# A change to a kernel

A Trainium2 kernel in raw Bass. Each change is traced through the code before it is run; then its result is given, and at the end why.

## The inputs

From the reference program:

~~~python
kernel_name = 'mk_flamingo_gated_d4_seqx_r4_f0add8'
~~~

The reference program's inputs, by name, type and shape:

~~~text
x: float32 [8, 256, 256]
ctx_768: float32 [8, 77, 192]
mask_BxS_bf1: bool [8, 256]
mask_BxS2_bf1: bool [8, 77]
g_xattn: float32 [4]
g_ffn: float32 [4]
L0_xattn_Wq: float32 [256, 128]
L0_xattn_Wk: float32 [192, 128]
L0_xattn_Wv: float32 [192, 256]
L0_xattn_W_film_in: float32 [256, 512]
L0_xattn_b_film_in: float32 [512]
L0_xattn_W_film_out: float32 [256, 512]
L0_xattn_b_film_out: float32 [512]
L0_xattn_g_norm_in: float32 [256]
L0_xattn_b_norm_in: float32 [256]
L0_xattn_g_norm_out: float32 [256]
L0_xattn_b_norm_out: float32 [256]
L0_xattn_g_ffn: float32 [256]
L0_xattn_b_ffn: float32 [256]
L0_xattn_W1: float32 [256, 1024]
L0_xattn_b1: float32 [1024]
L0_xattn_W2: float32 [1024, 256]
L0_xattn_b2: float32 [256]
L0_xattn_log_dt: float32 [256]
L0_xattn_A_re: float32 [256, 64]
L0_xattn_A_im: float32 [256, 64]
L0_xattn_C_re: float32 [256, 64]
L0_xattn_C_im: float32 [256, 64]
L0_xattn_D_skip: float32 [256]
L0_xattn_mod_gate: float32 []
L0_ffn_w_router: float32 [256, 8]
L0_ffn_w1: float32 [8, 256, 1024]
L0_ffn_b1: float32 [8, 1024]
L0_ffn_w2: float32 [8, 1024, 256]
L0_ffn_b2: float32 [8, 256]
L1_xattn_w_q: float32 [256, 1024]
L1_xattn_w_k: float32 [192, 1024]
L1_xattn_w_v: float32 [192, 1024]
L1_xattn_w_out: float32 [1024, 256]
L1_xattn_b_out: float32 [256]
L1_ffn_W1: float32 [8, 256, 1024]
L1_ffn_b1: float32 [8, 1024]
L1_ffn_W2: float32 [8, 1024, 256]
L1_ffn_b2: float32 [8, 256]
L1_ffn_Wr: float32 [256, 8]
L1_ffn_br: float32 [8]
L2_xattn_Wq: float32 [256, 1024]
L2_xattn_Wk: float32 [192, 1024]
L2_xattn_Wv: float32 [192, 1024]
L2_xattn_Wout: float32 [1024, 256]
L2_xattn_bout: float32 [256]
L2_ffn_router_w: float32 [8, 256]
L2_ffn_gate_w: float32 [8, 704, 256]
L2_ffn_up_w: float32 [8, 704, 256]
L2_ffn_down_w: float32 [8, 256, 704]
L3_xattn_Wq: float32 [256, 512]
L3_xattn_Wk: float32 [192, 512]
L3_xattn_Wv: float32 [192, 512]
L3_xattn_Wo: float32 [512, 256]
L3_xattn_bo: float32 [256]
L3_ffn_Wg: float32 [16, 256]
L3_ffn_We_gate: float32 [16, 128, 256]
L3_ffn_We_up: float32 [16, 128, 256]
L3_ffn_We_down: float32 [16, 256, 128]
L3_ffn_Ws_gate: float32 [512, 256]
L3_ffn_Ws_up: float32 [512, 256]
L3_ffn_Ws_down: float32 [256, 512]
L3_ffn_Wsg: float32 [1, 256]
~~~

## The kernel

This version passes the check below. Parts that the changes do not touch are left out, as marked.

~~~python
import math
from contextlib import ExitStack
import concourse.bass as bass
from concourse import mybir
F32 = mybir.dt.float32
F16 = mybir.dt.float16
U32 = mybir.dt.uint32
U8 = mybir.dt.uint8
ALU = mybir.AluOpType
ACT = mybir.ActivationFunctionType
X = mybir.AxisListType.X
P = 128
B, S, D = 8, 256, 256
# ... lines 14 to 26 left out
SIN_SCALE = -6.2831850
# ... lines 28 to 38 left out
C_TRI, C_IOTA, C_K16, C_MASK, C_PH, C_PHR, C_REV, C_SPARE, NCST = 128, 256, 272, 288, 296, 300, 304, 432, 464
# ... lines 40 to 45 left out
def build(nc, a, out):
    ctx = ExitStack()
    with ctx:
# ... lines 49 to 69 left out
        cst = sb("consts", [P, NCST])
        ident, iota = cst[:, 0:P], cst[:, C_IOTA:C_IOTA + 16]
# ... lines 72 to 81 left out
        dsk = sb("skip", [P, D // 8])
# ... lines 83 to 86 left out
        arena = sb("arena", [P, ARENA])
        ps = ctx.enter_context(nc.psum_tensor("ps", [P, 8, 512], F32))
# ... lines 89 to 94 left out
        class Area:
            def __init__(self, at=0):
                self.at = at
            def f32(self, *dims):
# ... lines 99 to 102 left out
                return shaped(v, dims)
            def f16(self, *dims):
# ... lines 105 to 108 left out
                return shaped(v, dims)
        def shaped(v, dims):
            if len(dims) == 1:
                return v
            names = "abcde"[:len(dims)]
            return v.rearrange(f"p ({' '.join(names)}) -> p {' '.join(names)}",
                               **{n: d for n, d in zip(names, dims)})
        s_const = sem("const_loaded")
        s_x = sem("x_loaded")
        s_ang = sem("angles_ready")
        s_dft = sem("waves_ready")
# ... lines 120 to 130 left out
        s_end = [sem(f"stage_end_{e}") for e in ("pe", "act", "dve")]
# ... lines 132 to 141 left out
        def barrier(eng, me, stage):
            eng.drain().then_inc(s_end[me], 1)
            for s in s_end:
# ... lines 145 to 151 left out
        def bcast(v, n):
            return v.unsqueeze(1).to_broadcast([v.shape[0], n, v.shape[1]])
# ... lines 154 to 160 left out
        class Norm:
# ... lines 162 to 202 left out
            def act_stats(self, ts=slice(0, NT)):
                act.activation(sm[:, 7, 0:1], eps_t[:], ACT.Sqrt)
                act.wait_ge(self.var, self.rv + 1)
                act.activation(sm[:, 3, ts], sm[:, 2, ts], ACT.Sqrt, bias=eps_t[:, 0:1]).then_inc(self.std, 1)
# ... lines 207 to 218 left out
            def dve_tiles(self):
                if self.affine:
                    dve.wait_ge(kg.s_t, 2)
                    dve.tensor_copy(sm[:, 6, 0:2 * KD], ps[:, 7, 0::P])
                    dve.drain().then_inc(kg.s_k, 1)
# ... lines 224 to 231 left out
            def pe_tiles(self):
                if self.affine:
# ... lines 234 to 236 left out
                    m.then_inc(kg.s_t, 1)
# ... lines 238 to 252 left out
            def act_hi(self, p):
                act.wait_ge(self.full, self.rt + p + 1)
                if self.affine:
                    for c in range(KD):
                        m = act.activation(self.halves(p, 0)[:, c, :], self.bank(p)[:, c, :], ACT.Identity,
                                           scale=self.affine[0][:, c:c + 1], bias=self.affine[1][:, c:c + 1])
                else:
                    m = act.activation(self.halves(p, 0), self.bank(p), ACT.Copy)
                m.then_inc(self.hi, 1)
            def act_tiles(self):
                act.wait_ge(self.var, self.rv + 2)
                if self.affine:
                    act.wait_ge(kg.s_k, 9)
                for p in range(self.PAIRS):
                    t = 2 * p + 1
                    act.activation(self.keep[:, t, :], self.src[:, t, :], ACT.Identity, scale=rstd[:, t:t + 1],
                                   bias=sm[:, 5, t:t + 1]).then_inc(self.xa, 1)
# ... lines 270 to 302 left out
        class Route:
            def __init__(self, name, layer):
# ... lines 305 to 334 left out
                self.nt, self.base, self.cum = (ar.f32(ne) for _ in range(3))
# ... lines 336 to 341 left out
                self.cp88 = shaped(self.cmp.rearrange("p a b -> p (a b)")[:, 0:ne * ne], (ne, ne))
# ... lines 343 to 352 left out
            def owners(self, at, n, cum):
                nth = iota16[0:1, 0:n].unsqueeze(2).to_broadcast([1, n, self.ne])
                dve.tensor_tensor(self.cmp[0:1, at:at + n], bcast(cum[0:1], n), nth, ALU.is_le)
            def places(self, pos):
# ... lines 357 to 361 left out
                dve.scalar_tensor_tensor(self.bs, self.bq, -2.0, self.base, ALU.mult, ALU.add)
# ... lines 363 to 385 left out
            def tiles(self):
# ... lines 387 to 392 left out
                if layer == 1:
                    dve.tensor_reduce(den[:, 1:2], total, X, ALU.add)
# ... lines 395 to 408 left out
                dve.tensor_reduce(self.base, self.c88, X, ALU.add)
                dve.tensor_reduce(self.bp, self.cp88, X, ALU.add)
                dve.drain()
                dve.tensor_tensor(self.cum, self.base, self.nt, ALU.add)
                self.places(pos)
                dve.tensor_tensor(self.pr, self.oh, self.pos2.unsqueeze(2).to_broadcast([P, NT, 2, ne]), ALU.mult)
                dve.drain()
                dve.tensor_reduce(tef, self.cmp[0:1], X, ALU.add)
                dve.tensor_reduce(self.slot, self.pr, X, ALU.add)
# ... lines 418 to 441 left out
                for c in range(4):
                    n = slice(8 * c, 8 * c + 8)
                    hi, lo = (v[:, 4 * c:4 * c + 4, :].rearrange("p t k -> p (t k)").unsqueeze(2)
                              for v in (self.thi, self.tlo))
                    dve.tensor_tensor(self.oh_hi[:, n, :], bcast(iota16[:, 0:cols], 8),
                                      hi.to_broadcast([P, 8, cols]), ALU.is_equal)
                    dve.tensor_tensor(self.oh_lo[:, n, :], bcast(iota16[:], 8), lo.to_broadcast([P, 8, P]), ALU.is_equal)
                    dve.drain().then_inc(self.s_oh, 1)
            def lists(self):
                ne, cols = self.ne, self.cols_
                ids, w = ps[:, 6, 0:cols], wgt[:, :, 0:ne].unsqueeze(2).to_broadcast([P, NT, 2, ne])
                dve.tensor_tensor(self.oh, self.oh, w, ALU.mult)
                dve.drain()
                dve.tensor_reduce(self.w2, self.oh, X, ALU.add)
# ... lines 456 to 464 left out
                spare_rows = cst[:, C_TOK + NT:C_TOK + NT + 2]
# ... lines 466 to 477 left out
                for h, to in enumerate((self.oh_tok, self.oh_hi)):
                    wv = self.wh[:, h].rearrange("p t k -> p (t k)").unsqueeze(2).to_broadcast([P, 2 * NT, GATHERS])
# ... lines 480 to 492 left out
            def pe_part(self):
# ... lines 494 to 496 left out
                for t in range(NT - 1):
                    rest = NT - 1 - t
                    src = self.h[:, t:t + 1, 0:ne].to_broadcast([P, rest, ne])
# ... lines 500 to 518 left out
            def act_part(self):
                act.wait_ge(self.arg, self.layer + 1)
                act.activation(self.e[:, :, 0:self.E], self.e[:, :, 0:self.E], ACT.Exp).then_inc(self.ex, 1)
                for t in range(NT):
                    if t % 4 == 0:
                        act.wait_ge(self.s_oh, 4 * self.layer + t // 4 + 1)
                    m = act.activation(self.oh_tok[:, 2 * t:2 * t + 2, :], self.oh_hi[:, 2 * t:2 * t + 2, :], ACT.Copy,
                                       scale=tok1[:, t:t + 1])
                    if t % 4 == 3:
                        m.then_inc(self.s_tk, 1)
            def dve_part(self):
# ... lines 530 to 541 left out
                m1 = self.mx[:, :, 0:1].to_broadcast([P, NT, ne])
                m2 = self.mx[:, :, 1:2].to_broadcast([P, NT, ne])
# ... lines 544 to 555 left out
                else:
                    io = bcast(iota[:, 0:ne], NT)
                    dve.tensor_tensor(s, io, self.ixf[:, :, 0:1].to_broadcast([P, NT, ne]), ALU.is_equal)
                    dve.tensor_tensor(t2, io, self.ixf[:, :, 1:2].to_broadcast([P, NT, ne]), ALU.is_equal)
# ... lines 560 to 563 left out
                dve.tensor_tensor(self.oh, iota[:, 0:ne].unsqueeze(1).unsqueeze(1).to_broadcast([P, NT, 2, ne]),
                                  self.ixf[:].unsqueeze(3).to_broadcast([P, NT, 2, ne]), ALU.is_equal)
                if layer == 3:
                    dve.tensor_tensor(self.less, bcast(iota, 16), iota.unsqueeze(2).to_broadcast([P, 16, 16]), ALU.is_lt)
# ... lines 568 to 570 left out
                if layer == 2:
                    dve.tensor_reduce(den, e[:, :, 0:ne], X, ALU.add)
# ... lines 573 to 575 left out
                if layer != 2:
                    dve.tensor_reduce(den, s, X, ALU.add)
# ... lines 578 to 582 left out
                dve.tensor_tensor(wgt[:, :, 0:ne], s, den.unsqueeze(2).to_broadcast([P, NT, ne]), ALU.mult)
# ... lines 584 to 602 left out
        class Ffn:
# ... lines 604 to 668 left out
            def pe_part(self, span=(0, NCH)):
# ... lines 670 to 680 left out
                def unit_up(i0, off, c, j):
                    n = self.unit(i0, off, c, j)
                    m = self.cols[j]
                    bk = self.bank(j)
                    pe.wait_ge(self.s_h, n + 1)
                    for g in range(2 if self.gated else 1):
                        for k in range(KD):
                            last = mm3(ps[0:m, bk + g, :],
# ... lines 689 to 691 left out
                def unit_down(i0, off, c, j):
# ... lines 693 to 697 left out
                    first = self.each or j == 0
                    final = self.each or j == self.nh - 1
                    if first:
                        pe.wait_ge(self.s_yfree, (n - self.units if self.each else step) + 1)
                    for q in range(Q):
# ... lines 703 to 706 left out
                        if first and self.b2_row is not None:
                            b2 = ex.bias2(off) if ex else b2m[:, 0, :]
                            pe.matmul(o, ones[0:33, :], b2, start=True, stop=False)
                        last = mm3(o, lambda h: self.hh[0:m, r, h, q * P:(q + 1) * P],
                                   lambda h: down(off, h, m, j),
                                   first and self.b2_row is None, final)
# ... lines 713 to 724 left out
            def act_part(self, span=(0, NCH), ahead=nothing):
                def unit_up(i0, off, c, j):
                    n = self.unit(i0, off, c, j)
                    m, r, bk = self.cols[j], j % self.R, self.bank(j)
# ... lines 729 to 732 left out
                    if self.bias1 is not None:
                        kw["bias"] = self.experts.bias1(off, j) if self.experts else b1c[:, self.bias1 + j:self.bias1 + j + 1]
                    to = self.hf[0:m, r, :] if self.gated else ps[0:m, bk, :]
                    act.activation(to, ps[0:m, bk, :], self.fn, scale=INV, **kw)\
# ... lines 737 to 739 left out
                    act.activation(self.hh[0:m, r, 0, :], ps[0:m, bk + 1 if self.gated else bk, :], ACT.Copy)\
                        .then_inc(self.s_hhi, 1)
                self.schedule(act.Fori, unit_up, nothing, nothing, nothing, span)
            def dve_part(self, span=(0, NCH), behind=nothing, beside=nothing):
                def unit_up(i0, off, c, j):
                    n = self.unit(i0, off, c, j)
                    m, r, bk = self.cols[j], j % self.R, self.bank(j)
                    hf = ps[0:m, bk + 1 if self.gated else bk, :]
# ... lines 748 to 772 left out
        class Sorted:
            R, CR, LAG = 4, 4, 3
            def __init__(self, name, cols, act_fn, gated, route, before=None):
# ... lines 776 to 791 left out
                if before is None:
# ... lines 793 to 804 left out
                    self.s_st = [sem(name + f"_rows_added_{c}") for c in range(2)]
# ... lines 806 to 808 left out
                else:
# ... lines 810 to 812 left out
                    self.s_st, self.s_yf = before.s_st, before.s_yf
# ... lines 814 to 864 left out
            def added(self, eng):
                for t in (NTILE - 1, NTILE - 2):
                    eng.wait_ge(self.s_st[t % 2], self.moved(t))
            def sp_part(self, sp, hook):
                sp.wait_ge(s_end[2], self.norm.stage)
# ... lines 870 to 949 left out
        class SortedACT:
            def __init__(self, F):
                self.F, self.slot_weights = F, nothing
            def turn(self, t):
                F, n = self.F, KD * self.F.rows(t)
                act.wait_ge(F.s_tf, F.tiles + t + 1)
                act.activation(F.xe[:, t % 2, 0, 0:n], ps[:, 6 + t % 2, 0:n], ACT.Copy).then_inc(F.s_th, 1)
            def up(self, t, j):
# ... lines 958 to 960 left out
                if F.gated:
                    act.activation(F.hf[0:m, r, 0:w], F.up_out(t, j, 0), F.fn, scale=INV).then_inc(F.s_act, 1)
                    act.wait_ge(F.s_upfree, n - F.units + 1)
                else:
                    act.activation(F.up_out(t, j, 0), F.up_out(t, j, 0), F.fn, scale=INV, bias=F.bias1(t % 2, j))\
                        .then_inc(F.s_act, 1)
                    act.wait_ge(F.s_act, n + 1)
                act.activation(F.hh[0:m, r, 0, 0:w], F.up_out(t, j, 1 if F.gated else 0), ACT.Copy).then_inc(F.s_hhi, 1)
# ... lines 969 to 995 left out
        class SortedPool:
# ... lines 997 to 1024 left out
            def add(self, t):
# ... lines 1026 to 1031 left out
                else:
                    pool.wait_ge(F.s_st[1 - k], F.moved(t - 1))
                    pool.memset(spare[:, 62:63], 0.0).then_inc(F.s_yf, 1)
                for q, n in enumerate(tile_columns(t)):
                    pool.indirect_dma_start(xacc, bass.IndirectOffsetOnAxis(ap=F.route.to[:, n:n + 1], axis=0),
                                            F.ysb[:, k, q * D:(q + 1) * D], None, compute_op=ALU.add)\
                        .then_inc(F.s_st[k], 16)
# ... lines 1039 to 1042 left out
        class Sparse:
            R, LAG = 4, 2
            def __init__(self, route, prev, other, shared):
# ... lines 1046 to 1060 left out
                self.s_rows = prev.s_in + prev.s_st
# ... lines 1062 to 1079 left out
            def sp_part(self, sp):
# ... lines 1081 to 1088 left out
                first = 0
                for i, (s_, n) in enumerate(self.loads):
                    e = sp.value_load(self.route.te[0:1, n:n + 1], min_val=0, max_val=15)
                    if i >= 8:
                        before = self.loads[i - 8][0]
                        for old in range(first, before):
                            self.store(sp, old)
                        first = before
# ... lines 1097 to 1099 left out
                for s_ in range(first, STEPS3):
# ... lines 1101 to 1182 left out
            def act_turn(self, s_):
# ... lines 1184 to 1186 left out
                act.activation(self.xe[:, s_ % 2, 0, :], ps[:, 6 + s_ % 2, :], ACT.Copy).then_inc(self.s_th, 1)
            def act_up(self, s_):
# ... lines 1189 to 1191 left out
                act.activation(self.hf[:, r, :], ps[:, r, 0:2 * P], ACT.Silu, scale=INV).then_inc(self.s_act, 1)
                act.wait_ge(self.s_upfree, self.F0 + s_ + 1)
                act.wait_ge(self.s_hfree, self.U0 + s_ + 1 - self.R)
                act.activation(self.hh[:, r, 0, :], ps[:, r, 2 * P:4 * P], ACT.Copy).then_inc(self.s_hhi, 1)
            def act_y(self, s_):
# ... lines 1197 to 1200 left out
                act.activation(self.ysb[:, r].rearrange("p k d -> p (k d)"), ps[:, 4 + r, :], ACT.Copy).then_inc(self.s_y, 1)
# ... lines 1202 to 1224 left out
        class Attn:
            def __init__(self, name, jobq, jobk, inner, dh, layer, merged, before=None):
# ... lines 1227 to 1231 left out
                self.scale = dh ** -0.5
# ... lines 1233 to 1303 left out
            def plan(self):
                G_ = self.G
                if self.merged:
                    self.first = [("kv", 0, e) for e in range(2 * self.NC + 10)]
                else:
                    self.first = [("k", 0, e) for e in range(self.NC // 4)] + \
                                 [("v", 0, e) for e in range(self.inner // 512)]
                self.first += [("q", 0, e) for e in range(self.NC // 2)]
                self.lead = [e for e in self.first if e[0] != "q" and (e[0] != "kv" or e[2] < 2 * self.NC)]
# ... lines 1313 to 1324 left out
                for k, b, g in self.first + [e for x_ in bodies for e in x_] + self.tail:
# ... lines 1326 to 1334 left out
            def walk(self, fori, eng):
                on_act = isinstance(eng, AttnACT)
                bodies, tail = (self.bodies_act, self.tail_act) if on_act else (self.bodies, self.tail)
                for e in self.first[len(self.lead):]:
# ... lines 1339 to 1376 left out
            def kv_entries(self, i):
                r = []
                if self.merged:
                    for c in range(self.NC):
                        for half in range(2):
                            n0 = half * (GA // 2)
                            def fill(bk, c=c, n0=n0):
                                for k in range(KC):
                                    m = mm3(ps[:, bk, 0:GA // 2], lambda h: self.wk(h, k, c),
                                            lambda h: ctxs[:, h, k, n0:n0 + GA // 2], k == 0, k == KC - 1)
                                return m
                            r.append((fill, [(lambda bk: ps[:, bk, 0:GA // 2],
                                              lambda h, c=c, n0=n0: self.k[:, h, c, n0:n0 + GA // 2], 0.5 * INV)]))
                    for kc, rows in enumerate(self.kc):
                        for half in range(2):
                            def fill(bk, kc=kc, rows=rows, half=half):
                                for k in range(KC):
                                    m = mm3(ps[0:rows, bk, :], lambda h: ctxs[:, h, k, kc * P:kc * P + rows],
                                            lambda h: self.wv(h, k, half * 512, 512), k == 0, k == KC - 1)
                                return m
                            r.append((fill, [(lambda bk, rows=rows: ps[0:rows, bk, :],
# ... lines 1398 to 1400 left out
                for c0 in range(0, self.NC, 4):
                    def fill(bk, c0=c0):
                        for c in range(4):
                            for k in range(KC):
                                m = mm3(ps[:, bk, c * G:(c + 1) * G], lambda h: self.wk(h, k, c0 + c),
# ... lines 1406 to 1408 left out
                    for b in range(self.hpc):
                        r0 = b * self.dh
                        dr.append((lambda bk, r0=r0: ps[r0:r0 + self.dh, bk, 0:4 * G].rearrange("p (c g) -> p c g", c=4),
                                   lambda h, r0=r0, b=b, c0=c0: self.k[r0:r0 + self.dh, h, c0:c0 + 4, b * G:(b + 1) * G], INV))
                    r.append((fill, dr))
                for half in range(self.inner // 512):
                    def fill(bk, half=half):
                        for k in range(KC):
                            m = mm3(ps[0:G, bk, :], lambda h: ctxs[:, h, k, bass.ds(i * G, G)],
                                    lambda h: self.wv(h, k, half * 512, 512), k == 0, k == KC - 1)
                        return m
                    r.append((fill, [(lambda bk: ps[0:G, bk, :],
                                      lambda h, half=half: self.v[0:G, h, half * 512:(half + 1) * 512], INV)]))
                return r
            def q_entries(self, i):
                r = []
                for c0 in range(0, self.NC, 2):
                    def fill(bk, c0=c0):
                        for c in range(2):
                            for k in range(KD):
                                m = mm3(ps[:, bk, c * S:(c + 1) * S], lambda h: self.wq(h, k, c0 + c),
                                        lambda h: xT[:, h, k, bass.ds(i * S, S)], k == 0, k == KD - 1)
                        return m
                    r.append((fill, [(lambda bk: ps[:, bk, :],
                                      lambda h, c0=c0: self.q[:, h, c0:c0 + 2, :].rearrange("p c n -> p (c n)"),
                                      (-3.0 if self.merged else -1.0) * self.scale * INV)]))
                return r
        class AttnPE:
# ... lines 1437 to 1484 left out
            def pv(self, g, bk, k):
                A = self.A
                if A.merged:
                    at = 0 if k == "pvhalf" else S
                    for kc in range(5):
                        rows = A.kc[kc]
                        m = mm3(ps[:, bk, at:at + S], lambda h: A.v[0:rows, h, kc, g * P:(g + 1) * P],
                                lambda h: A.pT[0:rows, g % 2, h, kc, :], kc == 0, kc == 4)
                else:
                    for c in range(2):
                        for b in range(2):
                            hd = 2 * c + b
                            col = (4 * g + hd) * A.dh
                            m = mm3(ps[b * 64:(b + 1) * 64, bk, c * S:(c + 1) * S],
# ... lines 1499 to 1501 left out
        class AttnACT:
            def __init__(self, A):
                self.A = A
            def event(self, k, b, g, i):
                A = self.A
                T, U, r = b * A.G + g + i * A.G, b * A.G + g, g % 2
                if k in ("kv", "k", "v", "q", "pv"):
                    key = (k, b, g)
                    act.wait_ge(A.s_pf, A.u(key, i) + 1)
                    for view, dst, scale in A.entry(k, b, g, i)[1] if k != "pv" else [A.odrain(g)]:
                        m = act.activation(dst(0), view(A.bank(key)), ACT.Copy, scale=scale)
                    m.then_inc(A.s_ph, 1)
                elif k == "scores":
                    for t in range(2):
                        act.wait_ge(A.s_ar, 2 * T + t + 1)
                        if A.merged:
                            act.activation(A.pr[:, r, t, :].rearrange("p (a n) -> p a n", a=2),
                                           ps[:, 2 * t:2 * t + 2, 0:GA // 2], ACT.Exp,
                                           scale=-1.0, bias=A.mx[:, r, t, 0:1],
                                           accum_out=A.sm[:, r, t, 0:1])
                            act.drain().then_inc(A.s_ex, 1)
                        else:
                            for h in range(4):
                                m = act.activation(A.pr[:, r, t, h, :], ps[:, 2 * r + t, h * G:(h + 1) * G], ACT.Exp,
                                                   scale=-1.0, bias=A.mx[:, r, t, h:h + 1])
                            m.then_inc(A.s_ex, 1)
                elif k == "norm":
# ... lines 1529 to 1531 left out
                    if A.merged:
                        for t in range(2):
                            act.activation(A.hl[:, r, t, 0, 0:GA], A.pr[:, r, t, :], ACT.Copy, scale=A.sm[:, r, t, 1:2])\
                                .then_inc(A.s_hi, 1)
                    else:
                        act.activation(A.heads(r, 0), A.pr[:, r, :, :, :], ACT.Copy).then_inc(A.s_hi, 2)
        class AttnDVE:
            def __init__(self, A):
                self.A = A
            def event(self, k, b, g, i):
                A = self.A
                T, r = b * A.G + g + i * A.G, g % 2
                if k in ("kv", "k", "v", "q", "pv"):
                    key = (k, b, g)
                    dve.wait_ge(A.s_ph, A.high[key] + A.sh * i + 1)
                    for view, dst, scale in A.entry(k, b, g, i)[1] if k != "pv" else [A.odrain(g)]:
                        m = dve.scalar_tensor_tensor(dst(1), view(A.bank(key)), scale, dst(0), ALU.mult, ALU.subtract)
# ... lines 1549 to 1572 left out
            def maxima(self, T, g, r):
                A = self.A
                for t in range(2):
# ... lines 1576 to 1579 left out
                    else:
                        src = ps[:, 2 * r + t, 0:4 * G].rearrange("p (h k) -> p h k", h=4)
                        dve.tensor_reduce(A.mx[:, r, t, :], src, X, ALU.min).then_inc(A.s_ar, 1)
            def norm(self, T, r):
# ... lines 1584 to 1587 left out
                else:
                    dve.tensor_reduce(A.sm[:, r, :, :], A.pr[:, r, :, :, :], X, ALU.add)
# ... lines 1590 to 1592 left out
                    dve.tensor_tensor(A.pr[:, r].rearrange("p t h k -> p (t h) k"), A.pr[:, r].rearrange("p t h k -> p (t h) k"),
                                      A.sm[:, r].rearrange("p t h -> p (t h)").unsqueeze(2).to_broadcast([P, 8, G]),
# ... lines 1595 to 1613 left out
        def odrain(A):
            def f(g):
                c0 = g - 1 if A.merged else 2 * g
                return (lambda bk: ps[:, bk, :],
# ... lines 1618 to 1649 left out
                A.walk(act.Fori, AttnACT(A))
                barrier(act, 1, stage)
            def dve_part():
                if not A.merged:
                    dve.memset(A.hl[:].rearrange("p r t h (c n) -> p (r t h c) n", n=P)[:, :, G:P], 0.0)
                else:
                    dve.memset(A.hl[:].rearrange("p r t h n -> p (r t h) n")[:, :, GA:5 * P], 0.0)
                dve.tensor_scalar(sm[:, 4, 0:1], tg[:, A.layer:A.layer + 1], INV, None, ALU.mult)
                dve.drain()
                A.walk(dve.Fori, AttnDVE(A))
                barrier(dve, 2, stage)
            prog["pe"].append(pe_part)
            prog["act"].append(act_part)
            prog["dve"].append(dve_part)
        def small(n):
            return xT[:].rearrange("p a b c -> p (a b c)")[:, 2 * D * n:2 * D * (n + 1)].bitcast(F32)
        ARE, AIM, CRE, CIM, LDT = (small(n) for n in range(5))
        DT, IMC, T1, T2, T3, DCR, DCI, RE, T4, T5, T6 = (small(n) for n in range(5, 16))
        class KGen:
            def __init__(self):
                ar = Area()
                self.y = ar.f32(D, 16)
                self.e1 = ar.f32(D, 16)
# ... lines 1673 to 1679 stand in the diff
                self.s_k = sem("kgen_sums_ready")
                self.s_st = sem("kgen_rows_ready")
                self.s_kd = sem("kernel_in_dram")
            ACTS = [("T1", "T1", "tanh", 1.0 / 16), ("T1", "T1", "tanh", 0.5), ("T2", "T2", "sin", 0),
                    ("T3", "T3", "sin", 0)]
            def act_part(self):
                n = [0]
                def step(dst, src, fn, **kw):
                    n[0] += 1
                    act.wait_ge(self.s_d, n[0])
                    act.activation(dst, src, fn, **kw)
                    act.drain().then_inc(self.s_a, 1)
                def times(dst, src, fn, k):
                    for a_ in range(16):
                        act.activation(dst[:, :, a_], src, fn, scale=float(a_ * k))
                    act.drain().then_inc(self.s_a, 1)
                act.wait_ge(s_const, N_CONST)
                act.activation(tg[:], sc[:, 0:8], ACT.Tanh)
                step(T1, LDT, ACT.Tanh, scale=1.0 / 16)
                step(T1, RE, ACT.Tanh, scale=0.5)
                step(T2, T2, ACT.Sin, scale=SIN_SCALE)
                step(T3, T3, ACT.Sin, scale=SIN_SCALE)
                times(self.y, IMC, ACT.Copy, 1)
                times(self.e2, IMC, ACT.Copy, 16)
                times(self.w, RE, ACT.Exp, 1)
                n[0] = 4
                step(self.v, self.v, ACT.Sin, scale=SIN_SCALE, bias=cst[:, C_PHR:C_PHR + 1])
                step(self.e1, self.e1, ACT.Sin, scale=SIN_SCALE, bias=cst[:, C_PHR + 1:C_PHR + 2])
# ... lines 1708 to 1718 stand in the diff
                def tt(o, a_, b_, op):
                    dve.tensor_tensor(o, a_, b_, op)
                    dve.drain()
                def ts(o, a_, s1, s2, op0, op1):
                    dve.tensor_scalar(o, a_, s1, s2, op0, op1) if s2 is not None else dve.tensor_scalar(o, a_, s1, None, op0)
                    dve.drain()
                def ask(count=1):
                    dve.drain().then_inc(self.s_d, count)
                    n[0] += count
                    dve.wait_ge(self.s_a, n[0])
                def wrap(dst, y, ph):
                    ts(dst, y, ph, ROUND, ALU.add, ALU.add)
                    dve.scalar_tensor_tensor(dst, dst, ROUND, y, ALU.subtract, ALU.subtract)
                    dve.drain()
                dve.wait_ge(s_const, N_CONST)
                ask()
                ts(T2, T1, -1.0, 1.0, ALU.mult, ALU.add)
                ts(T3, T1, 1.0, None, ALU.add, None)
                dve.reciprocal(T2, T2)
                dve.drain()
                tt(T2, T2, T3, ALU.mult)
                for _ in range(3):
                    tt(T2, T2, T2, ALU.mult)
# ... lines 1742 to 1780 left out
                tt(T6, CIM, T2, ALU.mult)
                tt(DCI, DCI, T6, ALU.add)
                def ready():
                    dve.drain().then_inc(self.s_d, 1)
                dve.wait_ge(self.s_a, 5)
                wrap(self.v, self.y, cst[:, C_PH:C_PH + 1])
                ready()
                dve.wait_ge(self.s_a, 6)
                wrap(self.e1, self.e2, cst[:, C_PH + 1:C_PH + 2])
                ready()
                wrap(self.y, self.e2, cst[:, C_PH + 2:C_PH + 3])
                ready()
                dve.wait_ge(self.s_a, 8)
                tt(self.v, self.v, self.w, ALU.mult)
                ready()
                dve.wait_ge(self.s_a, 9)
                tt(self.e1, self.e1, DCR.unsqueeze(2).to_broadcast([P, D, 16]), ALU.mult)
                dve.wait_ge(self.s_a, 10)
                tt(self.y, self.y, DCI.unsqueeze(2).to_broadcast([P, D, 16]), ALU.mult)
                tt(self.e1, self.e1, self.y, ALU.add)
                dve.wait_ge(self.s_a, 11)
                dve.tensor_tensor(self.e1, self.e1, self.w, ALU.mult)
                dve.drain().then_inc(self.s_t, 1)
# ... lines 1804 to 1819 stand in the diff
                for g in range(D // 8):
                    l = self.e1[:, 8 * g:8 * g + 8, :].rearrange("p d a -> p (d a)")
                    r = self.v[:, 8 * g:8 * g + 8, :].rearrange("p d a -> p (d a)")
                    m = pe.matmul(ps[:, g // 4, (g % 4) * P:(g % 4 + 1) * P], l, r, start=True, stop=True)
# ... lines 1824 to 1833 stand in the diff
        y = L0.f32(NT, D)
        rows = L0.f32(NROW)
        spec0 = L0.at
        spec = L0.f32(2, 2, B, D)
        f0s = L0.f32(NT, D)
        f0w = f0s.rearrange("p t d -> p (t d)")
# ... lines 1840 to 1846 stand in the diff
        stw = stg[:].rearrange("p a h n -> p (a h n)").bitcast(F32)
        base = stw[:, 3072:4096].rearrange("p (t c f) -> p t c f", t=2, c=2)
        khat = stw[:, 2048:3072].rearrange("p (t c d) -> p t c d", t=2, c=2)
        prod = stw[:, 0:2048].rearrange("p (n t b d) -> p n t b d", n=2, t=2, b=2)
        H0, DH0, KTOP = 4, 32, 32
        def row(n, w=D):
            return rows[:, n * D:n * D + w]
        class Attn0:
            def __init__(self):
                ar = Area(ystart)
                self.q = ar.f16(2, S)
                self.k = ar.f16(2, H0 * G)
                self.v = ar.f16(2, D)
                self.s = ar.f32(2, H0, G)
                self.w = ar.f32(2, H0, G)
                self.m1 = ar.f32(2, H0, 8)
                self.m2 = ar.f32(2, H0, 8)
                self.nm = ar.f32(2, H0)
                self.den = ar.f32(2, H0)
                self.am = ar.f32(2, G)
                self.amT = ar.f16(2, S)
                self.mb = ar.f32(B, G)
                self.e = ar.f32(2, H0, G)
# ... lines 1870 to 1882 left out
                self.s_kl = sem("s4_kernel_loaded")
# ... lines 1884 to 1900 left out
            def pe_kernel(self):
                pe.wait_ge(s_dft, 1)
# ... lines 1903 to 1908 left out
                for ft in range(2):
                    for c in range(2):
                        for lt in range(2):
                            m = pe.matmul(ps[:, 5 + ft, c * D:(c + 1) * D], base0[:, lt, c, ft * P:(ft + 1) * P], kt[:, lt, :],
# ... lines 1913 to 1915 left out
            def pe_step(self, i, prev, rounds, nxt):
# ... lines 1917 to 1945 left out
                if prev:
                    pe.wait_ge(self.s_lo, 3 * q + 2)
                    pe.wait_ge(s_pst, film_steps[0])
                    for t in range(2):
                        for bank, at in ((self.FIN[t], 256), (self.FOUT[t], 1280)):
                            r0 = 2 * D * (at == 1280)
                            pe.matmul(ps[:, bank, :], ones[0:33, :], frow[0:33, r0:r0 + 2 * D], start=True, stop=False)
                            for k in range(KD):
                                m = mm3(ps[:, bank, :], lambda h: xT[:, h, k, bass.ds((i - 1) * S + t * P, P)],
                                        self.w0(at + k * 2 * D, 2 * D), False, k == KD - 1)
                        m.then_inc(self.s_ff, 1)
                    pe.wait_ge(self.s_x, 2 * i)
                    for ft in range(2):
                        pe.wait_ge(self.s_uc, 2 * (i - 1) + ft + 1)
                        for c in range(2):
                            for t in range(2):
                                m = pe.matmul(ps[:, 7, c * D:(c + 1) * D], base[:, t, c, ft * P:(ft + 1) * P], xn[:, 2 * t],
                                              start=t == 0, stop=t == 1)
                        m.then_inc(self.s_r, 1)
            def kblocks(self, h):
                return [(self.k[DH0 * b:DH0 * (b + 1), h, b * G:(b + 1) * G], ps[DH0 * b:DH0 * (b + 1), 0, 0:G])
                        for b in range(H0)]
            def act_part(self):
                act.wait_ge(kg.s_kd, 128)
# ... lines 1970 to 1975 stand in the diff
                for ft in range(2):
                    act.wait_ge(self.s_kp, 2 + ft)
                    act.activation(khat[:, ft].rearrange("p c d -> p (c d)"), ps[:, 5 + ft, :], ACT.Copy, scale=1.0 / NF)\
                        .then_inc(self.s_ka, 1)
            def act_step(self, i, prev, rounds, nxt):
                q = i + 1
                act.wait_ge(self.s_f, 3 * q + 1)
                if prev:
                    act.activation(self.amT[0:G, 0, :], ps[0:G, 4, 0:S], ACT.Copy)
                    m = act.activation(self.v[0:G, 0, :], ps[0:G, 4, S:S + D], ACT.Copy, scale=INV)
                if nxt:
                    for o, v in self.kblocks(0):
                        act.activation(o, v, ACT.Copy, scale=INV)
                    m = act.activation(self.q[:, 0, :], ps[:, 0, P:P + S], ACT.Copy, scale=INV)
                m.then_inc(self.s_hi, 1 if prev else 2)
                if rounds:
                    act.wait_ge(self.s_arg, i + 1)
                    for t in range(2):
                        for h in range(H0):
                            m = act.activation(self.e[:, t, h, :], self.s[:, t, h, :], ACT.Exp,
                                               scale=DH0 ** -0.5, bias=self.nm[:, t, h:h + 1])
                    m.then_inc(self.s_ex, 1)
                if not prev:
                    return
                for t in range(2):
                    n = 2 * (i - 1) + t
                    act.activation(xn[:, 2 * t], xtext[:, n, :], ACT.Identity, scale=rstd[:, bass.ds(n, 1)],
                                   bias=sm[:, 5, bass.ds(n, 1)]).then_inc(self.s_n, 1)
                act.wait_ge(self.s_f, 3 * q + 2)
                settled(act)
                act.activation(xT[:, 0, :, bass.ds((i - 1) * S, S)], shaped(ps[:, 5, :], (KD, S)), ACT.Copy)\
                    .then_inc(self.s_hi, 1)
                for t in range(2):
# ... lines 2009 to 2011 left out
                    act.activation(f0s[:, n, :], ps[:, self.FOUT[t], 0:D], ACT.Copy, scale=INV).then_inc(self.s_fr, 1)
                for ft in range(2):
                    act.wait_ge(self.s_r, 2 * (i - 1) + ft + 1)
                    settled(act)
                    act.activation(spec[:, :, ft, bass.ds(i - 1, 1), :], shaped(ps[:, 7, :], (2, 1, D)), ACT.Copy)\
                        .then_inc(self.s_uc, 1)
            def dve_part(self):
                dve.tensor_tensor(iota16[:].rearrange("p (a b) -> p a b", b=16),
                                  cst[:, C_K16:C_K16 + 8].unsqueeze(2).to_broadcast([P, 8, 16]),
                                  bcast(iota, 8), ALU.add)
                dve.tensor_tensor(less[:], bcast(iota[:, 0:8], 8), iota[:, 0:8].unsqueeze(2).to_broadcast([P, 8, 8]), ALU.is_lt)
                dve.tensor_scalar(tok1[:], cst[:, C_TOK:C_TOK + NT], 1.0, None, ALU.add)
# ... lines 2024 to 2033 left out
            def dve_step(self, i, prev, rounds, nxt):
                q = i + 1
                if rounds:
                    dve.wait_ge(self.s_f, 3 * q)
                    for t in range(2):
                        dve.tensor_tensor(self.s[:, t], shaped(ps[:, 2 + t, 0:H0 * G], (H0, G)),
                                          self.mb[:, bass.ds(i, 1), :].to_broadcast([P, H0, G]), ALU.add)
# ... lines 2041 to 2055 left out
                if prev:
                    dve.wait_ge(self.s_hi, 2 * q + 2)
                    dve.tensor_tensor(xT[:, 1, :, bass.ds((i - 1) * S, S)], shaped(ps[:, 5, :], (KD, S)),
# ... lines 2059 to 2069 left out
                if rounds:
                    dve.drain()
                    dve.tensor_reduce(self.den[:], self.e[:], X, ALU.add)
# ... lines 2073 to 2075 left out
                    dve.tensor_tensor(self.den[:], self.den[:],
                                      tmk[:, bass.ds(2 * i, 2)].unsqueeze(2).to_broadcast([P, 2, H0]), ALU.mult)
                if rounds:
                    dve.drain()
                    dve.tensor_tensor(self.e[:], self.e[:], self.den[:].unsqueeze(3).to_broadcast([P, 2, H0, G]), ALU.mult)
                    dve.drain()
                    dve.tensor_reduce(self.am[:], self.e[:].rearrange("p t h g -> p t g h"), X, ALU.add)\
# ... lines 2083 to 2106 left out
        class Conv:
# ... lines 2108 to 2113 left out
            def kernel(self, c):
                return khat[:, :, c, :].unsqueeze(2).to_broadcast([P, 2, 2, D])
            def pe_part(self):
                for p in range(self.PAIRS):
                    pe.wait_ge(self.s_uv, p + 1)
                    for t in range(2):
                        for ft in range(2):
                            for c in range(2):
                                m = pe.matmul(ps[:, 2 * p + t, :], base[:, ft, c, t * P:(t + 1) * P],
# ... lines 2123 to 2143 left out
            def close(self, p):
                for t in range(2):
                    at = slice(4 * p + t, 4 * p + 4, 2)
                    dve.wait_ge(self.s_y, 2 * p + t + 1)
                    dve.tensor_tensor(y[:, at, :], shaped(ps[:, 2 * p + t, :], (2, D)), f0s[:, at, :], ALU.mult)
# ... lines 2149 to 2164 left out
        kg = KGen()
        prog["dve"].append(kg.dve_part)
        prog["act"].append(kg.act_part)
        prog["pe"].append(kg.pe_part)
# ... lines 2169 to 2290 left out
        e2 = Sorted("moe2", cols2, ACT.Silu, True, route(2), before=e0)
        experts(e2)
# ... lines 2293 to 2303 left out
        e3 = Sparse(r3, e2, e1, f3)
# ... lines 2305 to 2324 left out
        class Piece:
            def __init__(self, src, rows_, n, job=None, at=0, first=False, last=False, dram=None):
                self.src, self.rows, self.n, self.job, self.at = src, rows_, n, job, at
                self.first, self.last, self.dram = first, last, dram
# ... lines 2329 to 2333 left out
        def job_pieces(job, parts):
            r = []
            for n, (src, rows_, at) in enumerate(parts):
                w = src.shape[1]
                r.append(Piece(src, rows_, w, job=job, at=at, first=n == 0, last=n == len(parts) - 1).number)
# ... lines 2339 to 2369 left out
        STREAM += [a2, e2]
        HOOKS[e2] = job_pieces(J_X3, [(a["wx3"], P, 0), (a["wx3c"], CP, 2048)]) + job_pieces(J_SH, halves("ws3"))
# ... lines 2372 to 2375 left out
        STORES = {e0: STREAM[STREAM.index(e0) - 1], e1: BESIDE[a1][-1], e2: BESIDE[a2][-1], e3: BESIDE[a3][-1]}
# ... lines 2377 to 2390 left out
        def pool_piece(pool):
            def split(n):
                p = pieces[n]
                pool.wait_ge(s_raw[n % 2], 16 * (n // 2 + 1))
                if n in gates:
                    pool.wait_ge(s_end[2], gates[n])
                if p.first and p.job >= 2:
# ... lines 2398 to 2408 left out
                blocks = [(c, min(c + 1024, p.n)) for c in range(0, p.n, 1024)]
# ... lines 2410 to 2421 left out
                for c0, c1 in blocks:
# ... lines 2423 to 2425 left out
                for c0, c1 in blocks:
                    pool.tensor_copy(to[:, 0, at + c0:at + c1], raw[0:height, n % 2, c0:c1])
                pool.drain()
                for c0, c1 in blocks:
# ... lines 2430 to 2444 left out
        def _(sp):
            sp.dma_start(cst[:], a["cst"]).then_inc(s_const, 16)
# ... lines 2447 to 2452 left out
            sp.dma_start(dsk[0:P:16, :], a["dskip"]).then_inc(s_const, 16)
# ... lines 2454 to 2476 left out
            def kernel_rows():
                sp.wait_ge(kg.s_kd, 128)
# ... lines 2479 to 2508 left out
            for s in s_end:
# ... lines 2510 to 2512 left out
        def _(pool):
            start_carrier(pool)
            pool.memset(dsk[:], 0.0).then_inc(s_zero, 1)
# ... lines 2516 to 2521 left out
            pool.memset(frow[:], 0.0)
            pool.wait_ge(s_const, N_CONST)
            pool.tensor_copy(tri[:], cst[:, C_TRI:C_TRI + P])
            def angles():
                for k in range(16):
                    pool.tensor_scalar(odd[:, 16 * k:16 * k + 16], iota, 2.0, 32.0 * k + 1.0, ALU.mult, ALU.add)
                tok = cst[:, C_TOK:C_TOK + 2]
                pool.tensor_scalar(times_[:, 0:2], tok, 2.0 / (8 * NF), 1.0 / (8 * NF), ALU.mult, ALU.add)
                pool.tensor_scalar(times_[:, 2:4], tok, 1.0 / (4 * NF), 0.0, ALU.mult, ALU.add)
                pool.memset(quarter, -0.25 * SIN_SCALE)
                pool.drain()
                for n, table in enumerate((base, base0)):
                    for t in range(2):
                        pool.tensor_scalar(turns[:, t, :], odd, times_[:, 2 * n + t:2 * n + t + 1], 1.0, ALU.mult, ALU.mult)
                    pool.drain()
                    for c in range(2):
                        pool.tensor_scalar(table[:, :, c, :], turns, 0.25 * (1 - c), ROUND, ALU.add, ALU.add)
                    pool.drain()
                    for c in range(2):
                        pool.tensor_scalar(table[:, :, c, :], table[:, :, c, :], -ROUND, 0.0, ALU.add, ALU.add)
                    pool.drain()
                    for c in range(2):
# ... lines 2544 to 2550 stand in the diff
                n_step[0] += 1
                i.then_inc(s_pst, 1)
                pool.wait_ge(s_pst, n_step[0])
            ch = [ctxs[:, h].rearrange("p k n -> p (k n)") for h in range(2)]
            step(pool.tensor_copy(ch[0], ctxr))
            pool.tensor_tensor(ch[1], ctxr, ch[0], ALU.subtract)
            step(pool.tensor_scalar(rwr, rwr, WSCALE, 1.0, ALU.mult, ALU.mult))
            step(pool.tensor_copy(rws[:, 0], rwr))
            pool.tensor_tensor(rws[:, 1], rwr, rws[:, 0], ALU.subtract)
            step(pool.tensor_scalar(b2r, b2r, WSCALE, 1.0, ALU.mult, ALU.mult))
            step(pool.tensor_copy(b2s[:, 0], b2r))
            pool.tensor_tensor(b2s[:, 1], b2r, b2s[:, 0], ALU.subtract)
            pool.drain().then_inc(s_cdone, 1)
            def film_rows():
                gin, bin_, fi, fo = frr[:, 0:D], frr[:, D:2 * D], frr[:, 2 * D:4 * D], frr[:, 4 * D:6 * D]
                step(pool.tensor_scalar(frr[:, 2 * D:6 * D], frr[:, 2 * D:6 * D], sc[0:33, 8:9], 1.0, ALU.mult, ALU.mult))
                step(pool.tensor_scalar(fi[:, 0:D], fi[:, 0:D], 1.0, 1.0, ALU.mult, ALU.add))
                pool.tensor_scalar(fo[:, 0:D], fo[:, 0:D], 1.0, 1.0, ALU.mult, ALU.add)
                step(pool.tensor_tensor(bin_, bin_, fi[:, 0:D], ALU.mult))
                pool.tensor_tensor(fi[:, D:2 * D], fi[:, D:2 * D], bin_, ALU.add)
                step(pool.tensor_tensor(fi[:, 0:D], fi[:, 0:D], gin, ALU.mult))
                step(pool.tensor_scalar(frr[:, 2 * D:6 * D], frr[:, 2 * D:6 * D], WSCALE, 1.0, ALU.mult, ALU.mult))
                for r in (0, 32):
                    step(pool.tensor_copy(frow[r:r + 1], frr[r:r + 1, 2 * D:6 * D]))
# ... lines 2575 to 2586 stand in the diff
                elif isinstance(step_, Sorted):
                    SortedPool(step_, pool).run(lambda t: t - 3 in HOOKS[step_] and split(HOOKS[step_][t - 3]))
                else:
                    split(step_)
        @block.tensor
        def _(_pe):
            start_carrier(pe)
            for part in prog["pe"]:
                part()
        @block.scalar
        def _(_act):
            start_carrier(act)
            for part in prog["act"]:
                part()
        @block.vector
        def _(_dve):
            for part in prog["dve"]:
                part()
def kernel(**inputs):
    import numpy as np
    import concourse.bacc as bacc
    from concourse.bass_utils import run_bass_kernel_spmd as run
# ... lines 2609 to 2615 left out
    cst = np.zeros((P, NCST), np.float32)
    r = np.arange(P)
    cst[:, 0:P] = np.eye(P)
    cst[:, C_TRI:C_TRI + P] = r[:, None] < r[None, :]
    cst[:, C_IOTA:C_IOTA + 16] = np.arange(16)
    cst[:, C_K16:C_K16 + 16] = 16 * np.arange(16)
    cst[:, C_MASK:C_MASK + 8] = (r[:, None] // 16) == np.arange(8)
    cst[:, C_REV:C_REV + P] = np.eye(P)[::-1]
    cst[:, C_SPARE:C_SPARE + 2 * NT] = DROPPED + P * np.arange(2 * NT) + r[:, None]
    ph = np.where(r[:, None] < 64, [[0.25, 0.25, 0.5]], [[0.5, 0.0, 0.25]])
    cst[:, C_PH:C_PH + 3] = ph
    cst[:, C_PHR:C_PHR + 3] = ph * -SIN_SCALE
    a = {"cst": cst}
# ... lines 2629 to 2668 left out
~~~

## The check

Each version is built for the chip and then run in the instruction-level simulator with its race detector on. The run must end, and the outputs must be finite and agree with the reference within bounds. A version can fail by a data race, a semaphore race, a deadlock, NaN or inf, wrong values, a read of memory that it has not written, or a refusal by the build. The simulator fills memory that was never written with NaN and refuses most reads of bytes that still belong to an earlier tile.

## Change 1, to the kernel above

~~~diff
--- before.py
+++ after.py
@@ -1673,7 +1673,7 @@
                 self.e2 = ar.f32(D, 16)
                 self.v = ar.f32(D, 16)
                 self.w = ar.f32(D, 16)
-                self.kk = self.w[:, 0:32, :]
+                self.sums = self.w.rearrange("p a b -> p (a b)")
                 self.s_d = sem("kgen_dve")
                 self.s_a = sem("kgen_act")
                 self.s_t = sem("kgen_tables_ready")
@@ -1708,11 +1708,6 @@
                 step(self.y, self.y, ACT.Sin, scale=SIN_SCALE, bias=cst[:, C_PHR + 2:C_PHR + 3])
                 act.wait_ge(self.s_d, 8)
                 times(self.w, RE, ACT.Exp, 16)
-                act.wait_ge(s_ang, 1)
-                for table in (base, base0):
-                    act.activation(table[:, :, 0, :], table[:, :, 0, :], ACT.Sin, scale=SIN_SCALE, bias=quarter)
-                    act.activation(table[:, :, 1, :], table[:, :, 1, :], ACT.Sin, scale=SIN_SCALE)
-                act.drain().then_inc(s_dft, 1)
                 self.store()
             def dve_part(self):
                 n = [0]
@@ -1804,16 +1799,9 @@
                 dve.wait_ge(s_x, 16)
                 for t in range(NT):
                     dve.bn_stats(st6[:, t, :], x[:, t, :])
-                for bk in range(8):
-                    dve.wait_ge(self.s_k, bk + 1)
-                    m = self.e2.rearrange("p a b -> p (a b)")[:, 512 * (bk % 4):512 * (bk % 4 + 1)]
-                    m4 = shaped(m, (4, 8, 16))
-                    mask = cst[:, C_MASK:C_MASK + 8].unsqueeze(1).unsqueeze(3).to_broadcast([P, 4, 8, 16])
-                    dve.tensor_tensor(m4, shaped(ps[:, bk, :], (4, 8, 16)), mask, ALU.mult)
-                    dve.drain()
-                    dve.tensor_reduce(self.kk[:, 4 * bk:4 * bk + 4, :], m4.rearrange("p g d b -> p g b d"), X, ALU.add)
-                dve.drain()
-                dve.tensor_tensor(self.kk[:, :, 0], self.kk[:, :, 0], dsk[:], ALU.add)
+                dve.wait_ge(self.s_st, 1)
+                first = self.sums.rearrange("p (g e b) -> p g e b", e=8, b=16)[:, :, :, 0]
+                dve.tensor_tensor(first, first, dsk[:].unsqueeze(2).to_broadcast([P, D // 8, 8]), ALU.add)
                 dve.drain().then_inc(self.s_st, 1)
             def pe_part(self):
                 pe.wait_ge(self.s_t, 1)
@@ -1824,10 +1812,15 @@
                     if g % 4 == 3:
                         m.then_inc(self.s_k, 1)
             def store(self):
-                act.wait_ge(self.s_st, 1)
+                for bk in range(8):
+                    act.wait_ge(self.s_k, bk + 1)
+                    act.activation(self.sums[:, 512 * bk:512 * (bk + 1)], ps[:, bk, :], ACT.Copy)
+                act.drain().then_inc(self.s_st, 1)
+                act.wait_ge(self.s_st, 2)
+                blocks = self.sums.rearrange("p (g e b) -> p g e b", e=8, b=16)
                 for e in range(8):
                     act.dma_start(kdram.rearrange("(g e) (a b) -> e a g b", e=8, b=16)[e],
-                                  self.kk[16 * e:16 * e + 16]).then_inc(self.s_kd, 16)
+                                  blocks[16 * e:16 * e + 16, :, e, :]).then_inc(self.s_kd, 16)
         L0 = Area()
         xtext = L0.f32(NT, D)
         ystart = L0.at
@@ -1840,7 +1833,7 @@
         base0 = f0w[:, 1536:2560].rearrange("p (t c f) -> p t c f", t=2, c=2)
         kd = f0w[:, 2560:3072].rearrange("p (t l) -> p t l", t=2)
         kt = f0w[:, 3072:3584].rearrange("p (t d) -> p t d", t=2)
-        turns = f0w[:, 2560:3072].rearrange("p (t f) -> p t f", t=2)
+        turns = f0w[:, 3072:3584].rearrange("p (t f) -> p t f", t=2)
         odd = f0w[:, 3584:3840]
         times_ = f0w[:, 3840:3844]
         quarter = f0w[:, 3844:3845]
@@ -1970,6 +1963,11 @@
                 act.wait_ge(self.s_z, 1)
                 self.walk(act.Fori, self.act_step, self.act_kernel)
             def act_kernel(self):
+                act.wait_ge(s_ang, 1)
+                for table in (base, base0):
+                    act.activation(table[:, :, 0, :], table[:, :, 0, :], ACT.Sin, scale=SIN_SCALE, bias=quarter)
+                    act.activation(table[:, :, 1, :], table[:, :, 1, :], ACT.Sin, scale=SIN_SCALE)
+                act.drain().then_inc(s_dft, 1)
                 act.wait_ge(self.s_kp, 1)
                 act.activation(kt.rearrange("p t d -> p (t d)"), ps[:, 7, :], ACT.Copy).then_inc(self.s_ka, 1)
                 act.wait_ge(s_wdb, 128)
@@ -2544,7 +2542,6 @@
                         pool.tensor_tensor(table[:, :, c, :], table[:, :, c, :], turns, ALU.subtract)
                     pool.drain()
                 pool.drain().then_inc(s_ang, 1)
-            angles()
             pool.wait_ge(s_tmp, N_TMP)
             n_step = [0]
             def step(i):
@@ -2575,12 +2572,13 @@
                 step(pool.tensor_tensor(frow[32:33], frr[32:33, 2 * D:6 * D], frow[32:33], ALU.subtract))
                 film_steps.append(n_step[0])
             split = pool_piece(pool)
+            pool.wait_ge(kg.s_t, 1)
             for step_ in STREAM:
                 if step_ is e3:
                     e3.pool_part(pool)
                 elif step_ == "film rows":
-                    pool.wait_ge(s_end[2], 1)
                     film_rows()
+                    angles()
                 elif isinstance(step_, Attn):
                     for n in BESIDE[step_]:
                         split(n)
~~~

### Trace

1. The diff, in order.
   - `self.kk` (512 columns of `self.w`) becomes `self.sums`, all 4096 columns of it.
   - KGen's ACT part loses the `s_ang` wait, the sines on `base`/`base0` and the `s_dft` increment.
   - KGen's DVE part loses the mask-and-reduce loop over 8 banks; it waits `s_st` 1, adds `dsk`, increments `s_st`.
   - `store` copies PSUM banks 0..7 into `sums`, increments `s_st`, waits for 2, and stores `blocks`.
   - `turns` moves from f0w 2560:3072 to 3072:3584.
   - `act_kernel` gains the removed sines.
   - Pool runs `angles()` after `film_rows()`, loses the `s_end[2]` wait there, and waits `kg.s_t` 1 before STREAM.

2. Shapes of `sums`. `ar.f32(D, 16)` holds 256 x 16 = 4096 floats; 8 banks x 512 = 4096. For g = 0 the PE writes bank 0 columns 0:128; g = 17 gives bank 4 columns 128:256, sums columns 2176:2304 = 17 x 128; g = 31 gives bank 7 columns 384:512, sums 3968:4096. The view `(g e b)` with e=8, b=16 gives g = 32 and matches. No allocation grows.

3. Is the right block taken without the mask? Partition 16e+a holds d = 8g+e on the left side; column 16e'+b holds d = 8g+e' on the right. The mask kept e' equal to p // 16. `blocks[16 * e:16 * e + 16, :, e, :]` is [16, 32, 16] with e' = e. For e = 0 it reads partitions 0:16, columns 128g..128g+15; for e = 7 partitions 112:128, columns 128g+112..127. The target is `e a g b` indexed by e, also [16, 32, 16], last dim contiguous. Same numbers as the masked sum, so this closes.

4. The skip term. `dsk[0:P:16, :]` is loaded, the rest is Pool's zero. `first` is [P, 32, 8], b = 0, and `dsk[:].unsqueeze(2)` broadcasts to [P, 32, 8]. Partition 16e gets its skip at every e', of which the DMA reads only e' = e. Partitions with a > 0 add zero. Exact in-place addressing on a DVE op with SBUF operands starting at partition 0 is legal.

5. Does ACT overwrite `w` while it is read? DVE's last read is `dve.tensor_tensor(self.e1, self.e1, self.w, ALU.mult)`, then `dve.drain().then_inc(self.s_t, 1)`. PE waits `s_t` 1, reads `e1` and `v`, and increments `s_k`; ACT copies only after `s_k` 1. ACT's earlier writes of `w` ended in a drain. The write is ordered.

6. Semaphore `s_st`. ACT: `act.drain().then_inc(self.s_st, 1)` gives 1. DVE waits 1, adds, drains, gives 2. ACT waits 2, then issues the DMAs. Neither wait can be met by another increment, and the chain has no cycle: DVE's earlier wait is `s_x`, an input load. The Trainium skill's page on VectorE warns that the pipeline flush is no visibility fence; here the explicit drains carry increments, so that warning does not apply.

7. Semaphore `s_k` is also incremented by DVE in `dve_tiles` (ninth count). Could it satisfy ACT's wait for 8 early? DVE passes `dve.wait_ge(self.s_st, 1)` first, and ACT gives that only after its wait on `s_k` 8. Closed.

8. PSUM. ACT reads bank bk while PE fills bank bk+1 or later, as `s_k` steps per bank; the skill's PSUM page makes only same bank x quadrant accesses collide. The next PE writer is the norm, whose waits are left out. Any DVE signal after KGen follows `s_st` 1, hence all copies; any later ACT signal follows them in ACT order. A former guard on the DVE reader thus still covers the ACT reader.

9. How long is `sums` live? Until `s_kd` 128. With 128 partitions, KGen's `w` is arena columns 16384:20480. `spec` starts at 8192+NROW and overlaps it. `spec` is written by `act_step`, and Attn0's `act_part` opens with `act.wait_ge(kg.s_kd, 128)`. The Attn0 buffers start at 4096 with small sizes. `f0w[1536:]` was written by the early `angles()` with no order against ACT's `Exp` into `w`, so a passing run places it outside `w`; the new `turns` lies between `base0` and `odd`, outside too.

10. `turns` and `kd`. The SP loads `kd` after `s_kd` 128, which formerly followed `s_ang` through ACT's order. Now nothing orders the `kd` load against `angles()`. `kd` is 2560:3072, `turns` 3072:3584, `odd` 3584:3840, `base0` 1536:2560: disjoint. `turns` now shares bytes with `kt`. ACT writes `kt` in `act_kernel` after `act.wait_ge(s_ang, 1)`, and `angles()` ends with `pool.drain().then_inc(s_ang, 1)`. PE reads `kt` behind `s_ka`. Closed.

11. Late writing of `base` in `stg`. The staging pieces before "film rows" could be thought to touch stw 3072:4096. `base` formerly had to survive from the start through the steps, so no piece in that span writes there. The same holds for `base0`. `khat` at 2048:3072 keeps its `s_wdb` wait.

12. The removed `s_end[2]` wait. `film_rows` reads and writes `frr`, reads `sc`, writes `frow`. Both had to keep their contents from `s_tmp` and the memset until this point, so no other writer exists in between; the visible reader of `frow` waits `s_pst`. The step count is unchanged, as `angles()` uses no `step`. Fine.

13. Deadlock. Pool's `kg.s_t` 1 needs constants, ACT and DVE only; Pool's own `dsk` memset and `s_zero` come earlier. ACT in `act_kernel` waits `s_ang`, then gives `s_dft` before its wait on `s_kp`; PE in `pe_kernel` waits `s_dft` first. Pool reaches `angles()` right after `film_rows()`, which `pe_step` with `prev` (i = 1) already needs. The exact STREAM order and the walk are left out; no printed wait places a Pool piece ahead of film rows behind the kernel step.

14. Weighing: the riskiest new accesses are the ACT copies over all of `w`, closed by `s_k`/`s_t` before and `act.wait_ge(kg.s_kd, 128)` after, and the late `turns` writes, closed by the move onto `kt` and the `s_ang` wait. Values match by step 3. What remains is unseen guards and STREAM order. The forecast is a pass.

Verdict before the run: it passes the check (chance of passing: 85 in 100).

### Result

The version passed the check. It also gave the right result on a Trainium2 chip.

## Why change 1 passed

A near version failed with a data race:

~~~text
RaceCondition: Single-core race (core 0)
WRITE(arena) without proper synchronization with prior op WRITE(arena) that updates s4_kernel_loaded to 16, but this WRITE only waited on s4_kernel_loaded >= 0. The prior op is SDMA packets on HWDGE queue of SP (qSPDynamicHW) engines 0,1,2,3,4,5,6,7,8,9,10,11,12,13,14,15 (#33 on engine 0).
Prior Instruction I-92 :  SP DMACopy wait:S[kernel_in_dram]>=128 out=[dt.float32@arena_set+21504:[[23400, 128], [256, 2], [1, 256]]] in=[dt.float32@s4_kernel_set:[[256, 128], [32768, 2], [1, 256]]] queue=qSPDynamicHW mode=Copy oob_is_err=True cce_op=AluOpType.bypass single_packet=False ant_dge_precooked=True  update:S[s4_kernel_loaded]+=16
[cut]
~~~

From that version to this one:

~~~diff
--- before.py
+++ after.py
@@ -1834,5 +1834,5 @@
         kd = f0w[:, 2560:3072].rearrange("p (t l) -> p t l", t=2)
         kt = f0w[:, 3072:3584].rearrange("p (t d) -> p t d", t=2)
-        turns = f0w[:, 2560:3072].rearrange("p (t f) -> p t f", t=2)
+        turns = f0w[:, 3072:3584].rearrange("p (t f) -> p t f", t=2)
         odd = f0w[:, 3584:3840]
         times_ = f0w[:, 3840:3844]
~~~

The easiest place to break was the scratch `turns`. `angles()` now runs on Pool after `film_rows()`, while SP loads `kd` into f0w 2560:3072 behind `wait:S[kernel_in_dram]>=128` alone. Before the change ACT waited `s_ang` ahead of `self.store()`, so that count also implied that Pool had finished with `turns`. The change moves that wait to `act_kernel`, and the implied order is gone.

The near version kept `turns` at 2560:3072. Its message names SP's DMA, two blocks of 256 floats at arena column 21504, and a later WRITE that waited only for `s4_kernel_loaded >= 0`. The later instruction is not named; likely it is Pool's `pool.tensor_scalar(turns[:, t, :], ...)`.

The new line places `turns` at 3072:3584, on `kt`. ACT writes `kt` only after `act.wait_ge(s_ang, 1)`, and `angles()` ends with `pool.drain().then_inc(s_ang, 1)`. The rule comes from the message: an engine's write to bytes that SP's DMA wrote before needs a wait that covers that DMA. The Trainium skill's DMA page agrees that only the full completion count shows that data has landed.

The mask can go because the stores read only `blocks[16 * e:16 * e + 16, :, e, :]`, the blocks the mask kept.

The trace in hindsight. The forecast was right. Step 10 decided it: it found the lost order between the `kd` load and `angles()`, the disjoint ranges, and the `s_ang` wait in front of `kt`. The message confirms step 9: `kd` at 21504 puts f0w at 18944, so `base0` begins at 20480, exactly where `w` (16384:20480) ends.

Steps 8, 11, 12 and 13 leaned on left-out lines: the norm's PE waits, which staging pieces touch `base`, other users of `frr`, and the STREAM order. The pass settles these doubts for the simulator, and the chip run gave right values. Step 10's "PE reads `kt` behind `s_ka`" also rests on a left-out wait.

To carry over. When a producer is moved later and its wait moves with it, list every transfer that was ordered through that wait, and check that the producer's scratch shares no bytes with their destinations.
